# A change to a kernel

A Trainium2 kernel in Tile. Each change is traced through the code before it is run; then its result is given, and at the end why.

## The inputs

From the reference program:

~~~python
kernel_name = 'mk_adj_preln_d4_adj_64_70db6f'
~~~

The reference program's inputs, by name, type and shape:

~~~text
x: float32 [4096, 64]
adj: float32 [4096, 4096]
L0_gnn_intent_embeds: float32 [4096, 32]
L0_gnn_W_sp: float32 [6, 64, 32]
L0_gnn_a_sp: float32 [6, 64]
L0_gnn_W_int: float32 [2, 64, 32]
L0_gnn_a_int: float32 [2, 64]
L0_gnn_W_out: float32 [256, 64]
L0_gnn_a_out: float32 [128]
L1_gnn_r: float32 [1]
L1_gnn_w_att: float32 [128, 1]
L1_gnn_b_att: float32 [1]
L2_gnn_W: float32 [128, 64]
L2_gnn_b: float32 [64]
L3_gnn_weight: float32 [64, 64]
L3_gnn_bias: float32 [64]
~~~

## The kernel

This version passes the check below. Parts that the changes do not touch are left out, as marked.

~~~python
import math
from itertools import zip_longest
from contextlib import ExitStack, contextmanager
import concourse.bass as bass
import concourse.tile as tile
from concourse import bass_isa, mybir
from concourse.masks import make_identity
from concourse._compat import with_exitstack
F32 = mybir.dt.float32
BF16 = mybir.dt.bfloat16
F16 = mybir.dt.float16
F8 = mybir.dt.float8e4
# ... lines 13 to 22 left out
P = 128
# ... lines 24 to 26 left out
G = 512
# ... lines 28 to 54 left out
NS = HW // G
# ... lines 56 to 89 left out
):
# ... lines 91 to 99 left out
    cpool = ctx.enter_context(tc.tile_pool(name="const", bufs=1))
# ... lines 101 to 103 left out
    ident = cpool.tile([P, P], F32, name="ident")
    make_identity(nc, ident)
# ... lines 106 to 146 left out
    def transpose_to(dst, src, cols, pool, engine_copy):
        ps = pool.tile([P, G], F32, name="tr", tag="misc")
        for b, s in enumerate(src):
            nc.tensor.transpose(ps[:cols, b * P : (b + 1) * P], s, ident)
        engine_copy(dst, ps[:cols, : len(src) * P])
    def row_of(cols, pool):
        ps = pool.tile([P, G], F32, name="row", tag="misc")
        for b in range(GB):
            dg = spool.tile([P, P], F32, name="diag", tag="diag")
            nc.vector.tensor_scalar(dg, ident, cols[:, b : b + 1], None, ALU.mult)
# ... lines 157 to 160 left out
    def by_node(acc, width, pool, ps_pool):
        st = pool.tile([width, G], F32, name="sums", tag="sums", bufs=2)
        nc.scalar.copy(st, acc)
        ps = ps_pool.tile([P, GB, width], F32, name="sumsT", tag="misc")
        for b in range(GB):
            nc.tensor.transpose(ps[:, b, :], st[:, b * P : (b + 1) * P], ident[:width, :width])
# ... lines 167 to 218 left out
    with ExitStack() as l0:
# ... lines 220 to 240 left out
        with ExitStack() as ha:
            hp = ha.enter_context(tc.tile_pool(name="heads", bufs=1))
            work = ha.enter_context(tc.tile_pool(name="hwork", bufs=2))
            ps_acc = ha.enter_context(tc.tile_pool(name="ps_acc", bufs=6, space=PSUM))
# ... lines 245 to 293 left out
            pss = ps.tile([P, HO], F32, name="pss", tag="misc")
# ... lines 295 to 299 left out
            for b in range(NB):
                pw = ps.tile([P, HO + 2 * NH], F32, name="pwh", tag="misc")
# ... lines 302 to 324 left out
            for g in range(NG):
                wrow = work.tile([P, NH, G], F32, name="wrow", tag="wrow")
                for hd in range(NH):
                    pr = ps.tile([P, G], F32, name="prow", tag="misc")
# ... lines 329 to 355 left out
                for b in range(GB):
                    pt = ps.tile([P, NH // 2, P], F32, name="pairsT", tag="misc")
                    for k in range(NH // 2):
                        nc.tensor.transpose(
                            pt[:, k, :], pairs[:, k, b * P : (b + 1) * P], ident
                        )
                    nc.vector.tensor_copy(
                        na[:, b],
                        pt.rearrange("p k (s w) -> p (k s) w", s=2)[:, :, 0:O1],
# ... lines 365 to 371 left out
                for b in range(GB):
# ... lines 373 to 380 left out
                    pw = ps.tile([P, D + 2], F32, name="pwho", tag="misc")
# ... lines 382 to 393 left out
        with ExitStack() as oa:
            hp = oa.enter_context(tc.tile_pool(name="outatt", bufs=1))
            work = oa.enter_context(tc.tile_pool(name="owork", bufs=2))
            ps_acc = oa.enter_context(tc.tile_pool(name="ps_oacc", bufs=2, space=PSUM))
# ... lines 398 to 402 left out
            pss = ps.tile([P, D], F32, name="psso", tag="misc")
# ... lines 404 to 427 left out
    with ExitStack() as l1:
# ... lines 429 to 431 left out
        ps_acc = l1.enter_context(tc.tile_pool(name="ps_vacc", bufs=2, space=PSUM))
        ps_dist = l1.enter_context(tc.tile_pool(name="ps_dist", bufs=2, space=PSUM))
        ps = l1.enter_context(tc.tile_pool(name="ps_l1", bufs=2, space=PSUM))
# ... lines 435 to 520 left out
        with tc.issue_after(last_ln.ins):
            both = nc.scalar.preload_act_table_set("natural_log_exp_and_others")
        with tc.issue_after(both.ins):
# ... lines 524 to 616 left out
    with ExitStack() as l2:
        lp = l2.enter_context(tc.tile_pool(name="l2", bufs=1))
        work = l2.enter_context(tc.tile_pool(name="l2work", bufs=2))
        ps_acc = l2.enter_context(tc.tile_pool(name="ps_nacc", bufs=2, space=PSUM))
        ps = l2.enter_context(tc.tile_pool(name="ps_l2", bufs=3, space=PSUM))
# ... lines 622 to 628 left out
        for g in range(NG):
# ... lines 630 to 648 left out
            pz = ps.tile([P, GB, D], F32, name="pz", tag="misc")
# ... lines 650 to 669 left out
    with ExitStack() as l3:
        lp = l3.enter_context(tc.tile_pool(name="l3", bufs=1))
        work = l3.enter_context(tc.tile_pool(name="l3work", bufs=3))
        ps_acc = l3.enter_context(tc.tile_pool(name="ps_sacc", bufs=2, space=PSUM))
        ps = l3.enter_context(tc.tile_pool(name="ps_l3", bufs=2, space=PSUM))
# ... lines 675 to 689 left out
        after = lp.tile([P, P], BF16, name="after")
        nc.vector.scalar_tensor_tensor(after, ident, -BIG, aft, ALU.mult, ALU.add)
# ... lines 692 to 696 left out
        for g in range(NG):
# ... lines 698 to 701 left out
            pz = ps.tile([P, GB, D], F32, name="psup", tag="misc")
# ... lines 703 to 774 left out
):
# ... lines 776 to 787 left out
    cpool = ctx.enter_context(tc.tile_pool(name="const", bufs=1))
# ... lines 789 to 791 left out
    ident = cpool.tile([P, P], F32, name="ident")
    make_identity(nc, ident)
# ... lines 794 to 865 left out
    def inverse_root(name, v, pool):
# ... lines 867 to 870 left out
        for _ in range(3):
# ... lines 872 to 905 left out
    def layernorm_relu(pool=None, tag="wide"):
        with ExitStack() as ln:
            wide = pool or ln.enter_context(tc.tile_pool(name="ln", bufs=2))
            for bs in halves:
                for _ in norm_steps(bs, wide, tag, act=pool is None):
                    pass
    def transpose_to(dst, src, cols, pool, engine_copy):
        ps = pool.tile([P, G], F32, name="tr", tag="misc")
        for b, s in enumerate(src):
            nc.tensor.transpose(ps[:cols, b * P : (b + 1) * P], s, ident)
        engine_copy(dst, ps[:cols, : len(src) * P])
    def row_of(cols, pool):
        ps = pool.tile([P, G], F32, name="row", tag="misc")
        for b in range(GB):
            dg = spool.tile([P, P], F32, name="diag", tag="diag")
            nc.vector.tensor_scalar(dg, ident, cols[:, b : b + 1], None, ALU.mult)
# ... lines 922 to 925 left out
    def by_node(acc, width, pool, ps_pool):
        st = pool.tile([width, G], F32, name="sums", tag="sums", bufs=2)
        nc.scalar.copy(st, acc)
        ps = ps_pool.tile([P, GB, width], F32, name="sumsT", tag="misc")
        for b in range(GB):
            nc.tensor.transpose(ps[:, b, :], st[:, b * P : (b + 1) * P], ident[:width, :width])
# ... lines 932 to 940 left out
    whop = ctx.enter_context(tc.tile_pool(name="whop", bufs=1))
    who = whop.tile([P, NB, D + 2], F32, name="who")
    with ExitStack() as l0:
# ... lines 944 to 1012 left out
        mask_d = [
            [dram.tile([P, JT, HW], U8, name=f"edges{q}_{hf}") for hf in range(2)]
# ... lines 1015 to 1017 left out
        noedge_d = [
            [dram.tile([P, JT, HW], U8, name=f"noedge{q}_{hf}") for hf in range(2)]
# ... lines 1020 to 1022 left out
        mres = [mpool.tile([P, JT, HW], U8, name="mres", tag="mres") for _ in range(NQ)]
# ... lines 1024 to 1028 left out
        def transfers_after(src, *pairs):
            ins = nc.gpsimd.tensor_copy(tick.bitcast(src.dtype)[:, 0 : src.shape[1]], src)
            with tc.issue_after(ins.ins):
# ... lines 1032 to 1052 left out
        def behind(*marks):
            with ExitStack() as e:
                for i in marks:
                    e.enter_context(tc.issue_after(i))
                yield
# ... lines 1058 to 1063 left out
        def split_edges(pool, srow, negs, edges, n, step=DVE_STEP, others=True, bufs=2):
# ... lines 1065 to 1084 left out
            done_at[:] = [i.ins for i in at[-2:]]
# ... lines 1086 to 1092 left out
        idq = ident.rearrange("p (q c h) -> p q c h", q=4, c=4)
# ... lines 1094 to 1099 left out
        meanq = lp.tile([P, NH, 2, O], F16, name="meanq")
# ... lines 1101 to 1103 left out
        YC_d = dram.tile([NH, P, NB * 2 * O], F16, name="YC_d")
        orow_d = [dram.tile([1, HW], F32, name="orow_d") for _ in halves]
# ... lines 1106 to 1113 left out
        def value_tiles():
            return (
                vpool.tile([P, 4, NB, O], BF16, name="ybh", tag="ybh"),
                vpool.tile([P, NB, 2 * O], F16, name="ych", tag="ych"),
# ... lines 1118 to 1122 left out
        def value_part(hd, yb, yc, bs, src, s, pz):
# ... lines 1124 to 1133 left out
            hi, lo = (
                yc[:, bs, c * O : (c + 1) * O] if s else yb[:, c, bs].bitcast(F16) for c in range(2)
# ... lines 1136 to 1157 left out
        with ExitStack() as pa:
# ... lines 1159 to 1166 left out
            pm = ps.tile([P, HO], F32, name="pmh", tag="misc")
# ... lines 1168 to 1197 left out
            nc.vector.tensor_reduce(
                rows, ident.rearrange("p (q c) -> p q c", q=NS)[:, :, 0], AX.X, ALU.add
# ... lines 1200 to 1204 left out
            with in_order():
                nc.vector.tensor_reduce(fsum, FT[0:F, :], AX.X, ALU.add)
                for g in range(HW // G):
                    pr = (ps, ps2)[g % 2].tile([P, G], F32, name="psr", tag="misc")
# ... lines 1209 to 1212 left out
                for b0 in range(0, NB, 8):
                    pw = (ps, ps2)[b0 // 8 % 2].tile([P, 8, KZ], F32, name="pst", tag="misc")
# ... lines 1215 to 1250 left out
                pzs = [work.tile([P, NB // 2, O], F32, name="pz", tag="pz") for _ in halves]
                fss = [work.tile([P, NB, NH], F32, name="fs", tag="fs") for _ in range(2)]
# ... lines 1253 to 1262 left out
                valued = denominators(0, now[0]).ins
# ... lines 1264 to 1280 left out
        with ExitStack() as ha:
# ... lines 1282 to 1285 left out
            ps_acc = ha.enter_context(tc.tile_pool(name="ps_acc", bufs=1, space=PSUM))
            def row_scores(work, ps):
                sr = x_flat[:, 0 : 2 * G].rearrange("p (k i) -> p k i", k=2)
                for k in range(2):
                    pr = ps.tile([P, G], F32, name="prs", tag="misc")
# ... lines 1291 to 1300 left out
                pss = ps.tile([P, HO], F32, name="pss", tag="misc")
# ... lines 1302 to 1319 left out
            def other_products(k):
# ... lines 1321 to 1323 left out
                for b in range(0, 4, 2):
                    pw = ps.tile([P, 2, NH - 1, O], F32, name="pwh", tag="misc")
# ... lines 1326 to 1342 left out
            def scores_row(i):
                pr = ps.tile([HB, P], F32, name="pro", tag="misc")
                nc.tensor.transpose(pr, who[:, halves[i], D], ident)
# ... lines 1346 to 1348 left out
            def extremes(i, bs):
                t, v = who[:, bs, D + 1], who[:, bs, 0:D]
# ... lines 1351 to 1357 left out
            for hf in range(2):
# ... lines 1359 to 1366 left out
                em4 = work.tile([P, G], F16, name="em4", tag="em4")
                for hd in range(NH):
# ... lines 1369 to 1399 left out
                    ycn = hp.tile([P, NB, 2 * O], F16, name="ycn", tag="ycn")
# ... lines 1401 to 1406 left out
                    accL, accD = (ps_acc.tile([P, G], F32, name=n, tag=n) for n in ("accL", "accD"))
                    parts = [(accB, yb[:, c]) for c in range(3)]
                    if spatial:
                        parts = [(a, yb[:, c].bitcast(F16)) for c, a in enumerate((accB, accL))]
                    parts.append((accD, yb[:, len(parts)]))
                    def add_up(acc, values, moving, start, stop):
                        for k in range(NS):
                            ins = nc.tensor.matmul(
# ... lines 1415 to 1420 left out
                        return ins.ins
                    def empty_rows():
# ... lines 1423 to 1425 left out
                        pf = ps.tile([P, GB, NS, NH], F32, name="pf", tag="misc")
# ... lines 1427 to 1444 left out
                    for j0 in range(0, NB, 2):
# ... lines 1446 to 1459 left out
                        else:
                            with behind(*((valued,) if hf == 0 and first else ())):
# ... lines 1462 to 1473 left out
                        def inside(of_b):
                            for i, j in enumerate(range(j0, j0 + 2)):
                                for n, (acc, y) in enumerate(parts):
                                    if (acc is accB) not in of_b:
                                        continue
                                    ins = add_up(
# ... lines 1480 to 1486 left out
                            return ins
                        if j0 == NB - 2:
                            inside([False])
                            sums = inside([True])
                        elif j0 == 0 and not first:
                            sums = inside([True])
                        else:
                            sums = inside([True, False])
                        for i, j in enumerate(range(j0, j0 + 2)):
                            for c in range(2):
                                cs = slice(c * O, (c + 1) * O)
                                add_up(
                                    accC,
                                    yc[:, j, cs],
                                    lambda k, i=i: C[:, i, k * G : (k + 1) * G],
                                    start=j == 0 and c == 0,
                                    stop=False,
                                )
                                if whole:
                                    add_up(
                                        accC,
                                        ycn[:, j, cs],
                                        lambda k, i=i: B[:, i, k * G : (k + 1) * G],
                                        start=False,
                                        stop=False,
                                    )
                        if first and j0 == 4:
                            dm = ps.tile([P, G], F32, name="dm", tag="misc")
                        if first and j0 >= 4:
                            with behind(sums):
                                for j in range(counted, min(counted + 3, NB)):
                                    add_up(
                                        dm,
                                        YD[:, j].rearrange("p c h -> p (c h)"),
                                        lambda k, j=j: mres[j // JT].bitcast(F8)[
                                            :, j % JT, k * G : (k + 1) * G
                                        ],
                                        start=(j == 0),
                                        stop=(j == NB - 1),
                                    )
                                    counted = j + 1
                        if first and j0 == NB - 6:
                            assert counted == NB
                            with behind(*done_at):
                                empty_rows()
                        if j0 == 0 and not first:
                            inside([False])
                        if hf == 0 and hd > 0 and j0 % (NB // 2) == 8 and later:
                            transfers_after(B.bitcast(U8)[0:1, 0, 0:4], *later.pop(0))
                        if hf == 0 and first and j0 == 8:
                            with behind(sums, *done_at):
                                row_scores(work, ps)
                        if hf == 0 and first and j0 // 2 < NB // 4:
                            with behind(sums, *done_at):
                                other_products(j0 // 2)
                        if hf == 0 and first and j0 == NB // 2:
                            load_products(zt, hd + 1)
                        if j0 >= (NB - 8 if first else NB // 2 - 4):
                            with behind(*done_at):
                                for _ in range(2 if first else 1):
                                    next(coming, None)
                        if j0 >= 2 and pending:
                            next(pending, None)
                        if hf == 1 and hd == 1 and j0 == NB // 2:
                            with behind(*done_at):
                                scores_row(0)
                                extremes(0, halves[0])
                    for c in range(2):
                        for k in range(NS):
                            nc.tensor.matmul(
                                accC[k * O : (k + 1) * O, :],
                                lhsT=meanq[k * O : (k + 1) * O, hd, c, :],
                                rhs=em4[k * O : (k + 1) * O, :],
                                start=False,
                                stop=c == 1,
                            )
                    ev = by_g
                    if spatial:
                        nc.vector.tensor_scalar(ev[:, 1, :], accL, 1.0 / LO, None, ALU.mult)
                    nc.vector.tensor_copy(ev[:, 0, :], accD)
                    if spatial:
                        nc.vector.tensor_tensor(ev[:, 1, :], ev[:, 1, :], accB, ALU.add)
# ... lines 1569 to 1574 stand in the diff
                        num = x.rearrange("p b d -> p (b d)").rearrange("p (b c) -> p b c", b=HB)
                        nm = work.tile([P, HB, O], F32, name="nm", tag="nm")
                        rd = work.tile([P, HB], F32, name="rd", tag="rd", bufs=2)
# ... lines 1578 to 1588 stand in the diff
                        nmg = nm.rearrange("p (k b) o -> p b k o", b=GB)
                        whg = grouped(wh)
                        pt, pt1 = by_block(0), by_block(1)
                        rd2 = work.tile([P, HB], F32, name="rd2", tag="rd2")
                        nc.vector.tensor_reduce(grouped(rd), pt[:, :, :, 0:3], AX.X, ALU.add)
                        nc.vector.tensor_reduce(grouped(rd2), pt[:, :, :, 3:6], AX.X, ALU.add)
                        nc.vector.tensor_tensor(
                            nmg, pt1, whg.unsqueeze(3).to_broadcast([P, GB, NS, O]), ALU.mult
# ... lines 1597 to 1602 stand in the diff
                        nc.vector.tensor_scalar(rd, rd, 1e-30, None, ALU.max)
                        nc.vector.reciprocal(rd, rd)
                        nc.vector.tensor_scalar(rd, rd, Mh[:, hd : hd + 1], None, ALU.mult)
                        nc.vector.tensor_tensor(nmg, nmg, pt, ALU.add)
                        yield
                        nc.vector.tensor_tensor(
                            nm, nm, rd.unsqueeze(2).to_broadcast([P, HB, O]), ALU.mult
                        )
                        ng = by_g[:, 3].rearrange("p (b o) -> p b o", o=O)
                        nc.scalar.activation(ng, nm, AF.Relu, scale=-1.0)
                        relieved = nc.scalar.activation(ng, ng, AF.Exp, scale=-1.0)
                        relieved_at[:] = [relieved.ins]
                        nc.vector.scalar_tensor_tensor(
                            num[:, :, (hd % 4) * O : (hd % 4 + 1) * O], ng, -1.0, nm, ALU.add, ALU.max
                        )
                        if hd % 4 < 3:
                            return
                        yield
                        c = hd // 4
                        def product(bq):
                            pw = ps.tile([P, GB, D + 2], F32, name="pwho", tag="misc")
                            for b in range(GB):
                                made = nc.tensor.matmul(
                                    pw[:, b, :],
                                    lhsT=by_g[:, 3 - bq % 2, b * P : (b + 1) * P],
                                    rhs=rho[:, c, :],
                                    start=True,
                                    stop=True,
                                )
                            last_product[:] = [made.ins]
                            ws = who[:, hf * HB + bq * GB : hf * HB + (bq + 1) * GB, :]
                            if c == 0:
                                nc.vector.tensor_copy(ws, pw)
                            else:
                                nc.vector.tensor_tensor(ws, ws, pw, ALU.add)
                        for bq in range(NS):
                            yield
                            transpose_to(
                                by_g[:, 3 - bq % 2],
                                [num[:, bq * GB + b, :] for b in range(GB)],
                                P,
                                ps,
                                nc.scalar.copy,
                            )
                            if bq:
                                product(bq - 1)
                        yield
                        if final:
                            extremes(1, slice(HB, NB - GB))
                        product(NS - 1)
                    pending = finish_unit()
            for _ in pending:
                pass
            with in_order():
                scores_row(1)
                extremes(2, slice(NB - GB, NB))
            at_end = (relieved_at[0], last_product[0])
        ea.close()
        load_x()
        l0.close()
        lq = ctx.enter_context(tc.tile_pool(name="l1", bufs=1))
        KX = 8
        KA = D + KX
        def scalar_tile(name):
            return lq.tile([P, 1], F32, name=name)
        rt, rabs, sqc, cc = (scalar_tile(n) for n in ("rt", "rabs", "sqc", "cc"))
        nc.gpsimd.dma_start(rt, r_in.unsqueeze(0).to_broadcast([P, 1]))
        c2, m2c, p2c, s2c, cneg, maxn, hrow = (
            scalar_tile(n) for n in ("c2", "m2c", "p2c", "s2c", "cneg", "maxn", "hrow")
        )
        def radii():
            nc.vector.scalar_tensor_tensor(rabs, rt, -1.0, rt, ALU.mult, ALU.max)
            nc.vector.reciprocal(sqc, rabs)
            nc.vector.tensor_tensor(cc, rt, rt, ALU.mult)
            nc.vector.reciprocal(cc, cc)
            nc.vector.tensor_tensor(c2, cc, cc, ALU.mult)
            nc.vector.tensor_scalar(m2c, cc, -2.0, None, ALU.mult)
            nc.vector.tensor_scalar(s2c, sqc, math.sqrt(2.0) * DIST_S, None, ALU.mult)
            nc.vector.tensor_scalar(p2c, cc, 2.0, None, ALU.mult)
            nc.vector.tensor_scalar(cneg, cc, -1.0, None, ALU.mult)
            nc.vector.tensor_scalar(maxn, rabs, 1.0 - PROJ_EPS, None, ALU.mult)
            nc.vector.tensor_scalar(hrow, rabs, 0.5, None, ALU.mult)
            nc.vector.tensor_copy(ident16, ident)
# ... lines 1686 to 1695 left out
        XQ = who[:, :, 0:D1]
        XA_all, LD_all = (lq.tile([P, N], F32, name=n) for n in ("XAf", "LDf"))
        XC, XH, LC, LH = (
            t.bitcast(F16)[0:rows, i * N : (i + 1) * N]
# ... lines 1700 to 1703 left out
        ident16 = lq.tile([P, P], F16, name="ident16")
        MOV = lq.tile([P, N], BF16, name="MOV")
        last_log = []
        def layer1_nodes(bs, work, aug, last=False):
# ... lines 1708 to 1738 left out
            last_log[:] = [nc.scalar.activation(lb, zn, AF.Ln, bias=one_t, scale=-1.0).ins]
# ... lines 1740 to 1745 left out
            e16 = work.tile([P, n, 2, 2], F16, name="e16", tag="e16", bufs=1)
# ... lines 1747 to 1783 left out
        def layer1_sides(bs, bank, aug):
            for b0 in range(bs.start, bs.stop, OB):
                sides = (XC, C_XL, P), (LC, C_XH, P), (XH, C_XH2, KA), (LH, C_XH3, KA)
                for dst, c, cols in sides:
                    pt = bank()
                    for b in range(OB):
                        nc.tensor.transpose(
                            pt[:cols, b * P : (b + 1) * P], aug[:, b0 + b, c : c + cols], ident16
                        )
                    yield dst[:, b0 * P : (b0 + OB) * P], pt[:cols]
        def layer1_scores(bs, ps):
            n = bs.stop - bs.start
            parts = lq.tile([P, 3, n], F32, name="parts")
            p16 = lq.tile([P, 3, n], BF16, name="p16")
            tmp = lq.tile([P, n], F32, name="ptmp")
            lr_d = dram.tile([3, n * P], BF16, name="lr_d")
            nc.vector.tensor_copy(tmp, left[:, bs])
            for c in range(3):
                nc.vector.tensor_copy(p16[:, c], tmp)
                if c < 2:
                    nc.vector.tensor_tensor(tmp, tmp, p16[:, c], ALU.subtract)
            nc.vector.tensor_copy(parts, p16)
            pt = ps.tile([3 * n, P], F32, name="ppt", tag="misc")
            nc.tensor.transpose(pt, parts.rearrange("p c b -> p (c b)"), ident)
            rows = lq.tile([3 * n, P], BF16, name="prows")
            nc.vector.tensor_copy(rows, pt)
            nc.sync.dma_start(lr_d.rearrange("c (b p) -> (c b) p", b=n), rows)
            for r in range(0, 2 * O, O):
                nc.sync.dma_start(MOV[r : r + 3, bs.start * P : bs.stop * P], lr_d)
        HO2 = N // 4
        NK = HO2 // G
        OB = HO2 // P
        el = ctx.enter_context(ExitStack())
        wlast = el.enter_context(tc.tile_pool(name="wlast", bufs=2, side="right"))
        with ExitStack() as ob:
            hp = ob.enter_context(tc.tile_pool(name="outatt", bufs=1))
            work = ob.enter_context(tc.tile_pool(name="owork", bufs=2))
            ps_acc = ob.enter_context(tc.tile_pool(name="ps_oacc", bufs=6, space=PSUM))
            ps = ob.enter_context(tc.tile_pool(name="ps_omisc", bufs=2, space=PSUM))
            vals = who[:, :, 0:D]
            tcol = who[:, :, D + 1]
            nto = hp.tile([P, NB], F32, name="nto")
            wno = hp.tile([P, NB], F32, name="wno")
            td = hp.tile([P, NB], F32, name="td")
            fz = hp.tile([P, 2, NB], F32, name="fzo")
            Qo = hp.tile([P, 1], F32, name="Qo")
            srow = hp.tile([P, N], F32, name="srowo")
            YB = hp.tile([P, NB, 2, D], F16, name="YBo")
            YC = hp.tile([P, NB, 2, D], F16, name="YCo")
            YD1 = hp.tile([P, NB, O], BF16, name="YD1")
            YD2 = hp.tile([P, NB, O], BF16, name="YD2")
            nc.gpsimd.memset(YD1, 0.0)
            nc.gpsimd.memset(YD2, 0.0)
            YCn = hp.tile([P, NB // 8, 2, 2 * D], F16, name="YCn")
            negated = []
            aug = hp.tile([P, NB, C_EL + KX], F16, name="aug")
            meano = hp.tile([P, NK, 2, D], F16, name="meano")
            fold_1 = hp.tile([P, D], F32, name="fold_1")
            nc.vector.tensor_tensor(fold_1, ident[:, 0:D], ident[:, D:], ALU.add)
            fold_3 = hp.tile([P, D], F32, name="fold_3")
            nc.vector.scalar_tensor_tensor(
                fold_3, ident[:, D:], 1.0 / LO, ident[:, 0:D], ALU.mult, ALU.add
            )
            fold_4 = hp.tile([P, 3, NK], F32, name="fold_4")
            idq = ident.rearrange("p (q c) -> p q c", q=4)
            for i in range(2):
                nc.vector.tensor_reduce(
                    fold_4[:, i], idq[:, 0:NK, 3 * i : 3 * i + 3], AX.X, ALU.add
                )
            nc.vector.tensor_reduce(fold_4[:, 2], idq[:, NK:, 0:3], AX.X, ALU.add)
            m3 = spool.tile([P, 4], F32, name="m3")
            for u in range(4):
                us = slice(u % 2 * HO2, (u % 2 + 1) * HO2)
                nc.sync.dma_start(
                    srow[:, u * HO2 : (u + 1) * HO2],
                    orow_d[u // 2][:, us].to_broadcast([P, HO2]),
                )
            for bs in halves:
                nc.vector.tensor_scalar(nto[:, bs], tcol[:, bs], -1.0, None, ALU.mult)
            psv = ps.tile([P, 8, D], F32, name="psv", tag="misc")
            with behind(at_end[1]):
                for g in range(4):
                    nc.tensor.matmul(
                        psv,
                        lhsT=ones,
                        rhs=vals[:, g * 8 : (g + 1) * 8],
                        start=(g == 0),
                        stop=(g == 3),
                    )
# ... lines 1873 to 1878 stand in the diff
                nc.scalar.activation(fz[:, 1], td, AF.Exp, scale=ALPHA)
                nc.vector.tensor_tensor(Mo, m3[:, 2:3], m3[:, 3:4], ALU.max)
                nc.vector.tensor_scalar(Mo, Mo, 1e-30, None, ALU.max)
                nc.vector.reciprocal(Qo, Mo)
                nc.vector.tensor_scalar(Qo, Qo, VAL, None, ALU.mult)
                def parts(bs, i):
                    n = bs.stop - bs.start
                    fq = work.tile([P, NB // 4], F32, name="fq", tag="fq")[:, 0:n]
                    nc.vector.tensor_scalar(fq, fz[:, i, bs], Qo, None, ALU.mult)
                    pz = work.tile([P, NB // 4, D], F32, name="pzo", tag="pzo")[:, 0:n]
                    nc.vector.tensor_tensor(pz, vals[:, bs], over(fq, D), ALU.mult)
                    yield 1
                    y = (YB, YC)[i]
                    nc.scalar.copy(y[:, bs, 0], pz)
                    yield 1
                    nc.vector.tensor_tensor(y[:, bs, 1] if i else pz, pz, y[:, bs, 0], ALU.subtract)
                    yield 1
                    if i == 0:
                        nc.scalar.activation(y[:, bs, 1], pz, AF.Copy, scale=LO)
                        yield 1
                    elif bs.stop % 8 == 0:
                        b = bs.stop - 6
                        negated.append(
                            nc.vector.tensor_scalar(
                                YCn[:, b // 8],
                                YC[:, b : b + 2].rearrange("p i s d -> p i (s d)"),
                                -1.0,
                                None,
                                ALU.mult,
                            )
                        )
                def factors(i):
                    fs = work.tile([P, NB], F32, name="fso", tag="fso")
                    nc.vector.tensor_scalar(fs, fz[:, i], VAL, None, ALU.mult)
                    yield 1
                    p3 = [YD1[:, :, 3 * i + c] for c in range(3)]
                    for c in range(2):
                        nc.scalar.copy(p3[c], fs)
                        yield 1
                        nc.vector.tensor_tensor(fs if c == 0 else p3[2], fs, p3[c], ALU.subtract)
                        yield 1
                staggered(parts(slice(0, 2), 0), parts(slice(0, 2), 1))
                staggered(parts(slice(2, 8), 0), parts(slice(2, 8), 1), factors(0), factors(1))
                nc.vector.tensor_copy(YD2[:, :, 0:3], YD1[:, :, 3:6])
                for b in range(8, NB, 8):
                    staggered(*(parts(slice(b, b + 8), i) for i in range(2)))
                nc.vector.tensor_scalar(
                    wno, who[:, :, D], m3[:, 0:1], EXP_CAP, ALU.add, ALU.min
                )
                nc.scalar.activation(wno, wno, AF.Exp, scale=1.0 - ALPHA)
                wsum = spool.tile([P, D], F32, name="wsum")
                nc.vector.tensor_reduce(wsum, psv.rearrange("p b d -> p d b"), AX.X, ALU.add)
                mean = hp.tile([P, NK, D], F32, name="omean")
                nc.vector.tensor_scalar(mean[:, 0], wsum, Qo, 1.0 / N, ALU.mult, ALU.mult)
                for k in reversed(range(NK)):
                    r = (NK + k) * O
                    nc.vector.tensor_scalar(
                        mean[:, k], mean[:, 0], ident[:, r : r + 1], None, ALU.mult
                    )
                nc.scalar.copy(meano[:, :, 0, :], mean)
                nc.vector.tensor_tensor(
                    meano[:, :, 1, :], mean, meano[:, :, 0, :], ALU.subtract
                )
                sp = spool.tile([P, 1], F32, name="spo")
                nc.vector.tensor_tensor(sp, m3[:, 0:1], m3[:, 1:2], ALU.add)
                nc.vector.tensor_scalar(bad[:, 4 * NB + 1 : 4 * NB + 2], sp, SPREAD, None, ALU.is_gt)
            with tc.issue_after(negated[-1].ins):
                radii()
            def finish_unit(u, evs, between=lambda: None):
                evD, evB, evC = evs[0], evs[1 : 1 + NK], evs[1 + NK :]
                w2 = wno[:, u * OB : (u + 1) * OB].rearrange("p (k b) -> p b k", k=NK)
                pd = ps.tile([P, GB, 3, NK], F32, name="pdo", tag="misc")
                for b in range(GB):
                    nc.tensor.matmul(
                        pd[:, b].rearrange("p i k -> p (i k)"),
                        lhsT=evD[:, b * P : (b + 1) * P],
                        rhs=fold_4.rearrange("p i k -> p (i k)"),
                        start=True,
                        stop=True,
                    )
# ... lines 1959 to 1969 left out
                moved = []
                for k in range(NK):
                    nm = work.tile([P, GB, D], F32, name="nmo", tag="nmo")
                    for ev, fold, first in ((evB[k], fold_3, True), (evC[k], fold_1, False)):
                        pn = ps.tile([P, GB, D], F32, name="pno", tag="misc")
                        for b in range(GB):
                            nc.tensor.matmul(
                                pn[:, b, :],
                                lhsT=ev[:, b * P : (b + 1) * P],
# ... lines 1979 to 1989 left out
                    moved.append(nm)
                for k, nm in enumerate(moved):
# ... lines 1992 to 1995 left out
            for u in range(4):
                us = slice(u * HO2, (u + 1) * HO2)
                hs = slice((u % 2) * HO2, (u % 2 + 1) * HO2)
                accB, accC = (
                    [ps_acc.tile([P, G], F32, name="acco", tag="acc") for _ in range(NK)]
                    for _ in range(2)
                )
                dd = ps_acc.tile([P, G], F32, name="ddo", tag="acc")
                for q in range(NQ):
# ... lines 2005 to 2007 left out
                    for t in range(0, JT, 2):
# ... lines 2009 to 2011 left out
                        with behind(*(at_end[:1] if u == 0 and j0 < 4 else ())):
# ... lines 2013 to 2023 left out
                        if t:
                            with behind(*done_at):
# ... lines 2026 to 2030 left out
                            if u == 1 and j0 == 2:
                                with behind(kept.ins):
# ... lines 2033 to 2048 left out
                    with behind(sums.ins):
# ... lines 2050 to 2070 left out
                    elif u:
                        for _ in range(2):
                            next(beside, None)
                assert not u or next(beside, None) is None
                if u == 3:
                    layer1_scores(slice(0, NB - OB), ps)
                    with behind(*last_log):
# ... lines 2078 to 2080 left out
                em = work.tile([P, G], F16, name="emo", tag="emo", bufs=1)
                nc.vector.tensor_scalar(em, evD, 0.0, None, ALU.is_equal)
                evs = [evD]
                for k in range(NK):
                    ev = work.tile([P, G], F32, name="evB", tag="evB", bufs=NK)
                    (nc.vector.tensor_copy if k else nc.scalar.copy)(ev, accB[k])
                    evs.append(ev)
                for k in range(NK):
# ... lines 2089 to 2095 left out
                    ev = work.tile([P, G], F32, name="evC", tag="evC", bufs=NK)
                    (nc.vector.tensor_copy if k else nc.scalar.copy)(ev, accC[k])
                    evs.append(ev)
                pending = (u, evs)
            side = lambda: ps_acc.tile([P, OB * P], F16, name="trd", tag="acc")
            asked = []
            coming = layer1_sides(slice(0, NB - OB), side, aug)
            def ask(n=1):
                for _ in range(n):
# ... lines 2105 to 2107 left out
            with in_order():
# ... lines 2109 to 2135 left out
                for _ in chain:
# ... lines 2137 to 2169 left out
    def pairs_fast(es, VT, nodes, scales):
# ... lines 2171 to 2175 left out
        nc.vector.tensor_scalar(noid, ident, -2.0 * LMAX - 200.0, None, ALU.mult)
# ... lines 2177 to 2186 left out
        first, final = ({row[k] for row in rows} for k in (0, -1))
        ends, beside, seen = [], [True], set()
        edges, sig, far, accs, squares = {}, {}, {}, {}, {}
        with ExitStack() as ss:
# ... lines 2191 to 2256 left out
            def turn(gi, gj, t0):
                F_, v = far[gi, gj], sig[gi, gj]
                for t in range(t0, t0 + 2):
                    pf = ps_f.tile([P, G], F32, name="pf", tag="pf")
                    for b in range(GB):
                        nc.tensor.transpose(
                            pf[:, b * P : (b + 1) * P], F_[:, b, t * P : (t + 1) * P], ident
# ... lines 2264 to 2272 left out
            def sums(gi, gj, t0):
                begin, end = (gi, gj) in first, (gi, gj) in final
# ... lines 2275 to 2289 left out
            def last_column(gi, gj, t0):
                acci, accj, w = accs[gi], accs["j"], sig[gj, gi]
                begin, end = (gi, gj) in first, (gi, gj) in final
# ... lines 2293 to 2306 left out
            def bring(gi, gj):
# ... lines 2308 to 2313 left out
                if (gi, gj) in final:
# ... lines 2315 to 2325 left out
            def check_edges(n):
                for _ in range(n):
# ... lines 2328 to 2376 left out
    def finish_steps(bs, VQ, VT, fold_v, pabs, f, f2, kp, pf, ac2, wide, bank, beside):
# ... lines 2378 to 2383 left out
        for g in range(bs.start // GB, bs.stop // GB):
            pt = bank()[:, 0 : GB * D1].rearrange("p (b d) -> p b d", d=D1)
            for b in range(GB):
                c = (g * GB + b) * P
                nc.tensor.matmul(
                    pt[:, b, :], lhsT=VT[:, c : c + P], rhs=fold_v, start=True, stop=True
                )
            gs = slice(g * GB, (g + 1) * GB)
            nc.vector.tensor_tensor(VQ[:, gs, :], pt, over(pabs[:, gs], D1), ALU.mult)
# ... lines 2393 to 2474 left out
    def layers_fast(es, wide, nodes, ends, parts, ready, VT):
        HO2 = N // 4
        NK = HO2 // G
        HH, SS = parts
        cp = es.enter_context(tc.tile_pool(name="lconst", bufs=1))
        ids = ident.rearrange("p (q c) -> p q c", q=4)
# ... lines 2481 to 2485 left out
        nc.vector.scalar_tensor_tensor(
            fold_h, ident[:, D:], 1.0 / LO, ident[:, 0:D], ALU.mult, ALU.add
        )
        cnt16 = cp.tile([P, G], BF16, name="cnt16")
        ps = es.enter_context(tc.tile_pool(name="ps_l23", bufs=2, space=PSUM))
# ... lines 2491 to 2519 left out
        ends.append(nodes(0, lambda: ps.tile([P, G], F32, name="pvt", tag="misc"), [False]))
        with in_order():
            for quarter, after in zip(ends, ends[1:] + [iter(())]):
                most = 12
                for wait in quarter:
                    for _ in range(min(1, most) if wait else 0):
                        next(after, None)
                        most -= 1
        def not_before_nodes():
            return tc.issue_after(ready[-1].ins)
        with not_before_nodes():
# ... lines 2531 to 2541 left out
            nc.vector.scalar_tensor_tensor(
                tri, ident, MAX_NEIGH * VBITS, aft, ALU.mult, ALU.add
# ... lines 2544 to 2548 left out
            pm3 = ps.tile([P, D], F32, name="pm3", tag="misc")
# ... lines 2550 to 2571 left out
        def layer2_group(b0, part, deg):
            bs = slice(b0, b0 + GB)
            pz = ps.tile([P, GB, 2 * D], F32, name="pz", tag="misc")
# ... lines 2575 to 2610 left out
            pu = ps.tile([P, GB, D], F32, name="psup", tag="misc")
# ... lines 2612 to 2624 left out
        def in_turn(one, other):
            for n, _ in enumerate(zip_longest(one, other)):
                if n % 2 and len(todo) + len(ahead) > CHECKS_3:
                    with tc.issue_after((valued or ready)[-1].ins):
# ... lines 2629 to 2636 left out
        ps_acc = es.enter_context(tc.tile_pool(name="ps_sacc", bufs=2, space=PSUM))
# ... lines 2638 to 2643 left out
        accs = [rank_bank("nacc") for _ in range(NS)]
# ... lines 2645 to 2714 left out
        ev = [work.tile([P, G], F32, name="ev2", tag="ev2", bufs=NS) for _ in range(NS)]
        for k in range(NS):
            (nc.vector.tensor_copy if k % 2 else nc.scalar.copy)(ev[k], accs[k])
        pl = ps.tile([P, G], F32, name="plate", tag="misc")
        nc.tensor.matmul(pl, lhsT=lat, rhs=cnt16, start=True, stop=True)
        rank_rows(pl, 0)
        pd = ps.tile([P, GB, NS], F32, name="pdeg", tag="misc")
# ... lines 2722 to 2728 left out
        in_turn_all(*(layer2_group(g * GB, ev[g], deg[:, g, :]) for g in range(NS)))
        def segment(k):
# ... lines 2731 to 2749 left out
            ev = work.tile([P, G], F32, name="ev2", tag="ev2", bufs=NS)
            nc.scalar.copy(ev, acc)
            pd = ps.tile([P, GB], F32, name="pdeg1", tag="misc")
# ... lines 2753 to 2763 left out
            return layer2_group(HB + k * GB, ev, deg)
        in_turn(segment(0), segment(1))
        chains = zip_longest(segment(2), segment(3))
        def later_ranks():
            pl = ps.tile([P, G], F32, name="plate1", tag="misc")
# ... lines 2769 to 2779 left out
        def ranks(u, j0):
            pvs = {ik: rank_bank("pv") for ik in both[:-1]}
            pvs[both[-1]] = ps.tile([P, G], F32, name="pv", tag="misc") if u else rank_bank("pv")
# ... lines 2783 to 2809 left out
        def add_up(u, j0, w):
            if j0 == 0:
                accs[u] = [sum_bank("sacc") for _ in range(NK)]
# ... lines 2813 to 2823 left out
            ev = work.tile([P, NK, G], F32, name="ev3", tag="ev3")
            for k, acc in enumerate(accs.pop(u)):
                (nc.vector.tensor_copy if k else nc.scalar.copy)(ev[:, k, :], acc)
            return u, ev
        def bring(u, ev):
            for k in range(NK):
                b0 = (u * NK + k) * GB
                pn = ps.tile([P, GB, D], F32, name="pn3", tag="misc")
                for b in range(GB):
                    nc.tensor.matmul(
                        pn[:, b, :],
                        lhsT=ev[:, k, b * P : (b + 1) * P],
# ... lines 2836 to 2872 left out
    with ExitStack() as es:
# ... lines 2874 to 2880 left out
        def scales():
            nc.vector.tensor_copy(fold_v[:, 0:D], ident[:, 0:D])
            nc.vector.tensor_tensor(
                fold_v[:, D:], ident[:, D + 31 : D + 32], ident[:, P - 1 :], ALU.add
# ... lines 2885 to 2893 left out
        HH, SS = (
            t.rearrange("p (b s d) -> p b s d", s=2, d=D)
            for t in (XA_all.bitcast(F16)[:, 0:N], XA_all.bitcast(F16)[:, N:])
# ... lines 2897 to 2970 left out
~~~

## The check

Each version is built for the chip and then run in the instruction-level simulator with its race detector on. The run must end, and the outputs must be finite and agree with the reference within bounds. A version can fail by a data race, a semaphore race, a deadlock, NaN or inf, wrong values, a read of memory that it has not written, or a refusal by the build. The simulator fills memory that was never written with NaN and refuses most reads of bytes that still belong to an earlier tile. Tile gives a tile its slot at its first write; tiles of one tag take their slots in the order in which the code first writes them, while other ready work may be reordered; a deadlock over slots is found when the kernel is built.

## Change 1, to the kernel above

~~~diff
--- before.py
+++ after.py
@@ -1569,6 +1569,8 @@
                     else:
                         nc.scalar.copy(ev[:, 1, :], accB)
                     nc.scalar.copy(ev[:, 2, :], accC)
+                    moved, idle = [], accL
+                    lines = who.rearrange("p b d -> p (b d)").bitcast(F16)[:, 0:G]
                     def finish_unit(hf=hf, hd=hd, ev=ev, fme=fme):
                         final = hf == 1 and hd == NH - 1
                         wh = wn[:, hf * HB : (hf + 1) * HB, hd]
@@ -1578,11 +1580,13 @@
                         def by_block(s):
                             pt = ps.tile([P, GB, NS, O], F32, name="pt", tag="misc")
                             for b in range(GB):
-                                nc.tensor.transpose(
-                                    pt[:, b].rearrange("p k o -> p (k o)"),
-                                    ev[:, s, b * P : (b + 1) * P],
-                                    ident,
-                                )
+                                moved[:] = [
+                                    nc.tensor.transpose(
+                                        pt[:, b].rearrange("p k o -> p (k o)"),
+                                        ev[:, s, b * P : (b + 1) * P],
+                                        ident,
+                                    ).ins
+                                ]
                             return pt
                         def grouped(t):
                             return t.rearrange("p (k b) -> p b k", b=GB)
@@ -1597,6 +1601,12 @@
                         )
                         yield
                         pt = by_block(2)
+                        if final:
+                            with behind(moved[0]):
+                                for _ in range(16):
+                                    nc.tensor.matmul(
+                                        idle, lhsT=lines[:, 0:P], rhs=lines, start=True, stop=True
+                                    )
                         nc.vector.tensor_tensor(rd, rd, wh, ALU.mult)
                         nc.vector.tensor_tensor(rd, rd, rd2, ALU.subtract)
                         nc.vector.tensor_tensor(rd, rd, fme[:, hd], ALU.add)
@@ -1873,6 +1883,10 @@
             with in_order():
                 nc.vector.tensor_reduce(m3, mx.rearrange("p i c -> p c i"), AX.X, ALU.max)
                 m3 = col_maxs(m3, 4, "omax", hp)
+                spare = ps.tile([P, G], F32, name="spare", tag="misc")
+                lines = who.rearrange("p b d -> p (b d)").bitcast(F16)[:, 0:G]
+                for _ in range(16):
+                    nc.tensor.matmul(spare, lhsT=lines[:, 0:P], rhs=lines, start=True, stop=True)
                 Mo = hp.tile([P, 1], F32, name="Mo")
                 nc.vector.tensor_scalar(td, tcol, m3[:, 0:1], None, ALU.subtract)
                 nc.scalar.activation(fz[:, 0], td, AF.Exp)
~~~

### Trace

1. The diff, hunk by hunk.
   - Hunk at 1569: adds `moved, idle = [], accL` and `lines`, a view of `who` (fp32 SBUF) bitcast to `F16` and cut to 512 columns. Both are bound once per (hf, hd) unit.
   - Hunk at 1578: `by_block` still issues the same four transposes into `pt` (tag "misc"), and now keeps the last one's `.ins` in `moved`.
   - Hunk at 1597: in the final unit only, 16 matmuls into `idle` (PSUM tag "accL", bufs=1), stationary `lines[:, 0:P]`, moving `lines`, issued behind `moved[0]`.
   - Hunk at 1873: a new PSUM tile `spare` (pool `ps_omisc`, tag "misc", bufs=2), the same view `lines`, and 16 matmuls into `spare`.

2. Names and closures. Is `moved[0]` set before it is used? `pt, pt1 = by_block(0), by_block(1)` and then `pt = by_block(2)` run first in the same generator, each filling the list with one element, so `behind(moved[0])` receives an instruction. The closures read `moved`, `idle` and `lines` when the generator runs, not when it is defined. The matmuls need `final`, which is hf=1 and hd=NH-1. That is the last pass through the loops, so nothing rebinds the names before `for _ in pending: pass`. The later `moved = []` is local to the other `finish_unit(u, evs)`. Closed.

3. Shape of the view. `fold_1` adds `ident[:, 0:D]` to `ident[:, D:]` with ident 128 wide, so D = 64 and a row of `who` is NB·66 fp32 words. The slice of 512 fp16 elements is 1024 bytes, or 256 fp32 words: blocks 0, 1 and 2 whole (198 words) and 58 words of block 3. The stationary operand is [128, 128], the moving one [128, 512], and the output [128, 512] fp32 is 2 KiB, exactly one bank. The view starts at the start of `who`, so it is aligned for 2-byte elements. Both operands are fp16 in SBUF and the output is fp32 in PSUM. The Trainium skill's PSUM page allows TensorE that output. Legal.

4. Who wrote those bytes before the first new read? `product(bq)` writes `ws = who[:, hf * HB + bq * GB : ...]` with all D + 2 columns.
   - Trip hf=0, bq=0 covers blocks 0 to GB-1 = 3 (GB = G/P = 4), by `nc.vector.tensor_copy(ws, pw)` for c = 0 and then `tensor_tensor(ws, ws, pw, ALU.add)` for later c.
   - The pending generator of the last hf=0 unit is older in program order than the final unit's, so blocks 0 to 3 are complete.
   - The hf=1 products write from block HB on, outside the 1024 bytes.

   So the bytes are initialised, and Tile orders the read after those writes. No stale or unwritten read follows.

5. The bank `idle`. Do the new matmuls destroy a value still wanted? With `spatial`, `accL` is read by `nc.vector.tensor_scalar(ev[:, 1, :], accL, 1.0 / LO, ...)`, which precedes `finish_unit` in program order, so the overwrite is a tracked write after read. Without `spatial`, `parts` does not name accL in the printed lines and the matmul is its first write. No later unit takes the single "accL" slot, and `pending` is drained inside `ha`, before `ea.close()`. `start=True` clears the bits of this bank only, and the sums there are finished. No collision or lost sum follows.

6. Could the `behind` edge form a cycle? The transpose of `by_block(2)` needs ev and a "misc" slot, and neither depends on the 16 new matmuls. All are TensorE instructions in program order. No cycle.

7. The tile `spare`. "misc" in `ps_omisc` has two slots, and `ps_acc` there takes six, so eight banks in all, unchanged. `psv` is held until `nc.vector.tensor_reduce(wsum, psv...)`, later in the code. `spare` then takes the other slot. It has no reader, so its release waits only for its own 16 matmuls, which read only `who`. Whether `col_maxs` takes a tile of this pool is in left-out lines; in the printed call it is handed `hp`, an SBUF pool. The next "misc" tile, `pdo` or another, finds a slot once spare's matmuls or psv's reduction end. No slot deadlock shows.

8. What do the matmuls compute? `bitcast(F16)` does not convert: each fp32 word of `who` becomes two fp16 values.
   - Upper half: sign, 8 exponent bits and 7 mantissa bits. Its fp16 exponent is the top five bits of the fp32 exponent, all ones only for magnitudes near 2^121 or above, so it is finite for ordinary values.
   - Lower half: the low 16 mantissa bits. Its fp16 exponent field is mantissa bits 14 to 10. When all five are ones, the fp16 is inf or NaN.

   Are these bits zero by construction? `who` comes from `pw`, an fp32 product of `by_g` and `rho` accumulated in fp32 PSUM, copied without rounding and then possibly added to in fp32. The low mantissa bits are therefore effectively arbitrary, and about 1 in 32 lower halves is non-finite.

9. Counting. 128 partitions × 256 words give 32768 lower halves, so about 1024 non-finite fp16 elements. The stationary part (64 words per partition) has about 256 of them, spread over its rows. Each output element sums over 128 partitions, so one NaN or inf in the stationary column or moving column makes it non-finite. A moving lower-half column has about four bad rows in 128, and a stationary lower-half column the same. Most of the bank `idle` becomes NaN or inf at the first of the 16 matmuls, on every schedule.

10. Does the NaN reach an output? `idle` and `spare` have no reader after the matmuls, and later tiles in those banks begin with `start=True` or a transpose, which overwrite. The final outputs would be untouched. The remaining question is whether the check looks at operands and results on the way. The check counts "NaN or inf" as a failure by itself, and unwritten memory is marked by NaN, so a non-finite operand is what it watches for. The passing code's printed bitcasts differ in kind: `yb[:, c].bitcast(F16)` views a slot as fp16 values, and `mres` holds byte masks, whereas here raw fp32 words are read as fp16.

11. Ranking. Names, shapes, banks, slots and write order hold. The only fault is the reinterpretation of fp32 words as fp16, met first in the final unit's `idle` matmuls and again in `spare`. It is certain in the data. The open part is that the results are discarded, so a check that looked only at outputs would let it through. The forecast is a failure by NaN or inf on the way, at the first matmul that reads `lines`.

Verdict before the run: it produces NaN or inf (chance of passing: 32 in 100).

### Result

The version produced NaN or inf.

~~~text
NonfiniteError: who_93 has 1005 nan elements, 1.53350830078125%
~~~

## Trying a fix

Steps 8 and 9 found it. `who_93` is `who` read through `lines`: 1005 NaN at 1.53350830078125% means 65536 elements, the 128 × 512 moving operand. A repair must supply finite, written operands; the fp32 words themselves are such, without a new tile. Both sites need it.

~~~diff
--- before.py
+++ after.py
@@ -1571,5 +1571,5 @@
                     nc.scalar.copy(ev[:, 2, :], accC)
                     moved, idle = [], accL
-                    lines = who.rearrange("p b d -> p (b d)").bitcast(F16)[:, 0:G]
+                    lines = who.rearrange("p b d -> p (b d)")[:, 0:G]
                     def finish_unit(hf=hf, hd=hd, ev=ev, fme=fme):
                         final = hf == 1 and hd == NH - 1
@@ -1885,5 +1885,5 @@
                 m3 = col_maxs(m3, 4, "omax", hp)
                 spare = ps.tile([P, G], F32, name="spare", tag="misc")
-                lines = who.rearrange("p b d -> p (b d)").bitcast(F16)[:, 0:G]
+                lines = who.rearrange("p b d -> p (b d)")[:, 0:G]
                 for _ in range(16):
                     nc.tensor.matmul(spare, lhsT=lines[:, 0:P], rhs=lines, start=True, stop=True)
~~~

Both matmul groups now read `who` at its own dtype, as the `psv` matmuls already do, so no bit pattern is reinterpreted. The view grows to 512 fp32 words, blocks 0 to 7, all written by the hf=0 products. The output stays one bank and no tile is added. The remaining risk is a fault in order or slots that the NaN hid; steps 5 to 7 make it small. Chance of passing: 88 in 100.

The patched version passed the check.

The pass confirms that both groups of matmuls run on `who` at its own dtype and that steps 5 to 7's slots and order hold; the patched version was not run on a chip. It cures the fault at the operand and adds no explicit order; the wider view only makes the matmuls depend on the earlier writes of blocks 4 to 7 as well. It gives up the fp16 operands, and neither hunk was tested alone. For the `idle` matmuls, the fp16 tile `em4`, already read by the `accC` matmuls, is another source likely to serve.

## Why change 1 failed

A bitcast keeps the bits, so a 16-bit view of fp32 data holds mantissa bits that can decode to NaN or inf. The check refuses a matmul operand that holds NaN; that rule comes from the message. Before the change, the printed matmuls read `who` as fp32, as `vals` does.

On a chip (not run), the products have no printed reader, and the PSUM page says a `first_mm` matmul overwrites, so nothing printed carries the NaN to an output.

The trace in hindsight. Steps 8 and 9 decided it, and they hold: the exponent field of the low half, then the count. The result settles the doubt of steps 10 and 11: the check inspects an operand as it is read, so discarded products did not save the version. Step 11's placing of the first hit in the `idle` matmuls stays likely, since the message names only the operand. Step 7 rested partly on left-out lines for `col_maxs`. The `spare` slot and the `idle` bank stand in the patched version too, which supports steps 5 to 7.

To carry over. When a matmul, filler or not, reads an fp32 tile through a bitcast to a 16-bit float, work out what the low mantissa halves decode to. This check refuses a NaN operand of such a matmul even where the product is thrown away.
